# Reordering the per-batch schedule to overlap attention A, the two FFN passes and the next batch's head, with scratch buffers re-aliased to allow it

A Trainium2 kernel in raw Bass, reviewed for correctness before it was run.

## The reference

~~~python
import numpy as np
import jax
import jax.numpy as jnp
def _softmax(x, axis=-1):
    return jax.nn.softmax(x, axis=axis)
def _gelu(x):
    return jax.nn.gelu(x, approximate=True)
def _silu(x):
    return jax.nn.silu(x)
def _sigmoid(x):
    return jax.nn.sigmoid(x)
def _layernorm(x, axis=-1, eps=1e-05):
    m = jnp.mean(x, axis=axis, keepdims=True)
    v = jnp.var(x, axis=axis, keepdims=True)
    return (x - m) / jnp.sqrt(v + eps)
def _scatter_add(tgt, idx, src, axis=0):
    return tgt.at[idx].add(src)
def _segment_sum(src, seg, n):
    return jax.ops.segment_sum(src, seg, n)
kernel_name = 'mk_hybrid_d1_jaxref_r8_6378d1'
def setup_inputs(seed: int=0):
    np.random.seed(seed)
    _w = jnp.asarray
    def _L0_attn_a_setup():
        import jax, jax.numpy as jnp
        import numpy as np
        HDC_DIM = 512
        N_HEADS = 4
        HEAD_DIM = HDC_DIM // N_HEADS
        def _ste_sign(w):
            alpha = jnp.mean(jnp.abs(w), axis=-1, keepdims=True)
            hard = alpha * jnp.sign(w)
            hard = jnp.where(hard == 0, alpha, hard)
            return jax.lax.stop_gradient(hard - w) + w
        key = jax.random.key(seed)
        kx, kq, kk, kv = jax.random.split(key, 4)
        B, T = (4, 256)
        x = jax.random.normal(kx, (B, T, HDC_DIM), dtype=jnp.float32)
        bv_q = jax.random.normal(kq, (N_HEADS, HEAD_DIM), dtype=jnp.float32) * 0.02
        bv_k = jax.random.normal(kk, (N_HEADS, HEAD_DIM), dtype=jnp.float32) * 0.02
        bv_v = jax.random.normal(kv, (N_HEADS, HEAD_DIM), dtype=jnp.float32) * 0.02
        return {'x': x, 'bv_q': bv_q, 'bv_k': bv_k, 'bv_v': bv_v}
    _L0_attn_a_in = _L0_attn_a_setup()
    def _L0_attn_b_setup():
        import math
        import jax, jax.numpy as jnp
        import numpy as np
        NUM_HEADS = 32
        HIDDEN = 512
        HEAD_DIM = HIDDEN // NUM_HEADS
        NEG_INF = -1e+30
        def _alibi_slopes(n: int) -> jnp.ndarray:
            cp2 = 2 ** math.floor(math.log2(n))
            base = 2.0 ** (-2.0 ** (-(math.log2(cp2) - 3)))
            slopes = base ** np.arange(1, cp2 + 1, dtype=np.float64)
            if cp2 != n:
                extra_base = 2.0 ** (-2.0 ** (-(math.log2(2 * cp2) - 3)))
                rem = min(cp2, n - cp2)
                extra = extra_base ** np.arange(1, 1 + 2 * rem, 2, dtype=np.float64)
                slopes = np.concatenate([slopes, extra])
            return jnp.asarray(slopes, dtype=jnp.float32)
        key = jax.random.key(seed)
        k1, k2, k3 = jax.random.split(key, 3)
        B, S = (2, 256)
        hidden_states = jax.random.normal(k1, (B, S, HIDDEN), dtype=jnp.float32)
        Wqkv = jax.random.normal(k2, (HIDDEN, NUM_HEADS * HEAD_DIM + 2 * HEAD_DIM), dtype=jnp.float32) * 0.02
        Wo = jax.random.normal(k3, (HIDDEN, HIDDEN), dtype=jnp.float32) * 0.02
        return {'hidden_states': hidden_states, 'Wqkv': Wqkv, 'Wo': Wo}
    _L0_attn_b_in = _L0_attn_b_setup()
    def _L0_ffn_setup():
        import jax, jax.numpy as jnp
        import numpy as np
        @jax.custom_vjp
        def ste_sign(w):
            return jnp.sign(w)
        def _ste_fwd(w):
            return (jnp.sign(w), w)
        def _ste_bwd(w, g):
            mask = ((w > -1) & (w < 1)).astype(g.dtype)
            return (g * mask,)
        ste_sign.defvjp(_ste_fwd, _ste_bwd)
        key = jax.random.key(seed)
        k = jax.random.split(key, 6)
        B, S, H, O, E = (4, 256, 512, 512, 8)
        return {'x': jax.random.normal(k[0], (B, S, H), dtype=jnp.float32), 'weight': jax.random.normal(k[1], (O, H), dtype=jnp.float32) * 0.02, 'bias': jax.random.normal(k[2], (O,), dtype=jnp.float32) * 0.02, 'gate_w': jax.random.normal(k[3], (E, H), dtype=jnp.float32) * 0.02, 'in_channel_scale': jax.random.normal(k[4], (E, H), dtype=jnp.float32), 'out_channel_scale': jax.random.normal(k[5], (E, O), dtype=jnp.float32)}
    _L0_ffn_in = _L0_ffn_setup()
    _d = {'L0_attn_a_x': _L0_attn_a_in['x'], 'L0_attn_a_bv_q': _L0_attn_a_in['bv_q'], 'L0_attn_a_bv_k': _L0_attn_a_in['bv_k'], 'L0_attn_a_bv_v': _L0_attn_a_in['bv_v'], 'L0_attn_b_Wqkv': _L0_attn_b_in['Wqkv'], 'L0_attn_b_Wo': _L0_attn_b_in['Wo'], 'L0_ffn_weight': _L0_ffn_in['weight'], 'L0_ffn_bias': _L0_ffn_in['bias'], 'L0_ffn_gate_w': _L0_ffn_in['gate_w'], 'L0_ffn_in_channel_scale': _L0_ffn_in['in_channel_scale'], 'L0_ffn_out_channel_scale': _L0_ffn_in['out_channel_scale']}
    _x0 = _d['L0_attn_a_x']
    _d['L0_attn_a_x'] = jax.random.normal(jax.random.fold_in(jax.random.key(seed), 1), (2, 1024, 512), dtype=_x0.dtype)
    del _x0
    return _d
def reference(L0_attn_a_x, L0_attn_a_bv_q, L0_attn_a_bv_k, L0_attn_a_bv_v, L0_attn_b_Wqkv, L0_attn_b_Wo, L0_ffn_weight, L0_ffn_bias, L0_ffn_gate_w, L0_ffn_in_channel_scale, L0_ffn_out_channel_scale):
    def _L0_attn_a_ref(x, bv_q, bv_k, bv_v):
        import jax, jax.numpy as jnp
        import numpy as np
        HDC_DIM = 512
        N_HEADS = 4
        HEAD_DIM = HDC_DIM // N_HEADS
        def _ste_sign(w):
            alpha = jnp.mean(jnp.abs(w), axis=-1, keepdims=True)
            hard = alpha * jnp.sign(w)
            hard = jnp.where(hard == 0, alpha, hard)
            return jax.lax.stop_gradient(hard - w) + w
        B, T, D = x.shape
        H, HD = (N_HEADS, HEAD_DIM)
        scale = HD ** (-0.5)
        q_bind = _ste_sign(bv_q)
        k_bind = _ste_sign(bv_k)
        v_bind = _ste_sign(bv_v)
        xh = x.reshape(B, T, H, HD)
        Q = xh * q_bind
        K = xh * k_bind
        V = xh * v_bind
        scores = jnp.einsum('bthd,bshd->bhts', Q, K) * scale
        causal = jnp.tril(jnp.ones((T, T), dtype=bool))
        attn = jnp.where(causal, jax.nn.sigmoid(scores * 4.0), 0.0)
        out = jnp.einsum('bhts,bshd->bthd', attn, V)
        return out.reshape(B, T, D)
    def _L0_attn_b_ref(hidden_states, Wqkv, Wo):
        import math
        import jax, jax.numpy as jnp
        import numpy as np
        NUM_HEADS = 32
        HIDDEN = 512
        HEAD_DIM = HIDDEN // NUM_HEADS
        NEG_INF = -1e+30
        def _alibi_slopes(n: int) -> jnp.ndarray:
            cp2 = 2 ** math.floor(math.log2(n))
            base = 2.0 ** (-2.0 ** (-(math.log2(cp2) - 3)))
            slopes = base ** np.arange(1, cp2 + 1, dtype=np.float64)
            if cp2 != n:
                extra_base = 2.0 ** (-2.0 ** (-(math.log2(2 * cp2) - 3)))
                rem = min(cp2, n - cp2)
                extra = extra_base ** np.arange(1, 1 + 2 * rem, 2, dtype=np.float64)
                slopes = np.concatenate([slopes, extra])
            return jnp.asarray(slopes, dtype=jnp.float32)
        B, S, H = hidden_states.shape
        nH, d = (NUM_HEADS, HEAD_DIM)
        scale = d ** (-0.5)
        qkv = hidden_states @ Wqkv
        q = qkv[..., :nH * d].reshape(B, S, nH, d)
        k = qkv[..., nH * d:nH * d + d]
        v = qkv[..., nH * d + d:]
        scores = jnp.einsum('bqhd,bkd->bhqk', q, k) * scale
        pos_q = jnp.arange(S)[:, None]
        pos_k = jnp.arange(S)[None, :]
        slopes = _alibi_slopes(nH)
        alibi = slopes[:, None, None] * (pos_k - pos_q).astype(jnp.float32)
        causal = pos_k <= pos_q
        scores = jnp.where(causal[None, None], scores + alibi[None], NEG_INF)
        probs = jax.nn.softmax(scores, axis=-1)
        attn = jnp.einsum('bhqk,bkd->bqhd', probs, v).reshape(B, S, H)
        return attn @ Wo
    def _L0_ffn_ref(x, weight, bias, gate_w, in_channel_scale, out_channel_scale):
        import jax, jax.numpy as jnp
        import numpy as np
        @jax.custom_vjp
        def ste_sign(w):
            return jnp.sign(w)
        def _ste_fwd(w):
            return (jnp.sign(w), w)
        def _ste_bwd(w, g):
            mask = ((w > -1) & (w < 1)).astype(g.dtype)
            return (g * mask,)
        ste_sign.defvjp(_ste_fwd, _ste_bwd)
        B, S, H = x.shape
        xf = x.reshape(-1, H)
        router_logits = xf @ gate_w.T
        routing = jax.nn.softmax(router_logits.astype(jnp.float32), axis=1).astype(x.dtype)
        in_scale = routing @ in_channel_scale
        out_scale = routing @ out_channel_scale
        wb = ste_sign(weight)
        out = xf * in_scale @ wb.T * out_scale + bias
        return out.reshape(B, S, -1)
    x = L0_attn_a_x
    x = x + _L0_attn_a_ref(_layernorm(x, axis=-1), L0_attn_a_bv_q, L0_attn_a_bv_k, L0_attn_a_bv_v)
    x = x + _L0_ffn_ref(_layernorm(x, axis=-1), L0_ffn_weight, L0_ffn_bias, L0_ffn_gate_w, L0_ffn_in_channel_scale, L0_ffn_out_channel_scale)
    x = x + _L0_attn_b_ref(_layernorm(x, axis=-1), L0_attn_b_Wqkv, L0_attn_b_Wo)
    x = x + _L0_ffn_ref(_layernorm(x, axis=-1), L0_ffn_weight, L0_ffn_bias, L0_ffn_gate_w, L0_ffn_in_channel_scale, L0_ffn_out_channel_scale)
    return x
_drawn_inputs = setup_inputs
def setup_inputs(seed=0):
    import zlib
    import numpy as np
    out = dict(_drawn_inputs(seed))
    spreads = {}
    factors = {'L0_attn_a_bv_q': 24.415,
     'L0_attn_a_bv_k': 23.875,
     'L0_attn_b_Wqkv': 3.28,
     'L0_attn_b_Wo': 3.368,
     'L0_ffn_bias': 7.441}
    for name, (base, spread) in spreads.items():
        noise = np.random.default_rng([zlib.crc32(name.encode()), seed]).standard_normal(out[name].shape)
        drawn = base * np.exp(spread * noise) if base else spread * noise
        out[name] = jnp.asarray(drawn.astype(out[name].dtype))
    for name, factor in factors.items():
        out[name] = (out[name] * factor).astype(out[name].dtype)
    return out
~~~

## The kernel before

This version passed the check below.

Parts that the change does not touch are left out, as marked.

~~~python
from contextlib import ExitStack
import numpy as np
import concourse.bass as bass
import concourse.mybir as mybir
F32 = mybir.dt.float32
F32R = mybir.dt.float32r
BF16 = mybir.dt.bfloat16
ALU = mybir.AluOpType
ACT = mybir.ActivationFunctionType
AX = mybir.AxisListType
B, T, D = 2, 1024, 512
P = 128
NT = T // P
KT = D // P
CH = 512
NC = T // CH
TPC = CH // P
HA = 4
HB, DH = 32, 16
HP = P // 2
G = HB // 2
GQ = 4
QR = 32
E = 8
EPS = 1e-5
NEG = -1e30
R_SLOPE, R_OFF, R_MAX = 3 * DH, 3 * DH + 2, 3 * DH + 4
NFIX = HP - R_SLOPE
NQS = 3
RS = 64
NPAIR = 3
NPB = 6
WORK = 2 * HA * T + 4 * TPC * CH
NKST = sum(2 * P * (a + 1) for a in range(NT // 2))
LEAD = 4
MAX_RATE = 3
MOVE_BEHIND = 4
TAIL_AT = 54
LAG = 2
def plan():
    units, events, count = [], [], {"act": 0, "dve": 0}
    def unit(who, kind, *args):
        count[who] += 1
        units.append(dict(kind=kind, args=args, who=who, order=count[who], k=len(units), slot=len(units) % NPAIR))
        events.append(("unit", units[-1]))
    def step(kind, *args):
        events.append((kind,) + args)
    def norm(b, l, c, stats=TPC):
        for t in range(TPC * (c + 1) - stats, TPC * (c + 1)):
            step("stats", b, l, t)
        step("norm", b, l, c)
    def turn(b, l, c):
        for t in range(TPC * c, TPC * (c + 1), 2):
            unit("act", "turn", b, l, t)
    def outs(b, f, *tiles):
        for t in tiles:
            unit("dve", "out", b, f, t)
            if f == 1 and t % 2 == 1:
                step("store", b, t - 1)
    def head(b):
        norm(b, 0, 0)
        turn(b, 0, 0)
        step("qT", b, 0)
    head(0)
    for b in range(B):
        norm(b, 0, 1)
        for m in range(NC * HA):
            c, h = divmod(m, HA)
            if m == 2:
                turn(b, 0, 1)
                step("qT", b, 1)
            for i in range(0, TPC * (c + 1), 2):
                unit("act", "sig", b, m, i)
            if m >= 1:
                step("weigh", b, m - 1)
            if m == HA + 1:
                norm(b, 1, 0)
        turn(b, 1, 0)
        unit("dve", "logits", b, 0, 0)
        step("weigh", b, NC * HA - 1)
        step("soft", b, 0, 0)
        norm(b, 1, 1)
        unit("act", "rT", b, 0, 0)
        unit("dve", "ins", b, 0, 0, 0)
        unit("dve", "ins", b, 0, 0, 1)
        turn(b, 1, 1)
        unit("dve", "logits", b, 0, 1)
        outs(b, 0, 0, 1)
        step("soft", b, 0, 1)
        outs(b, 0, 2)
        unit("act", "rT", b, 0, 1)
        outs(b, 0, 3)
        unit("dve", "ins", b, 0, 1, 0)
        unit("dve", "ins", b, 0, 1, 1)
        outs(b, 0, 4)
        norm(b, 2, 0)
        outs(b, 0, 5, 6)
        turn(b, 2, 0)
        outs(b, 0, 7)
        norm(b, 2, 1)
        for c in range(NC):
            if c == 1:
                turn(b, 2, 1)
            unit("dve", "q", b, c, 0)
            unit("dve", "q", b, c, 1)
            unit("act", "k", b, c)
            unit("act", "v", b, c)
            if c == 0:
                step("stack", b, 0)
                step("stack", b, 1)
        tail = [lambda: norm(b, 3, 0), lambda: turn(b, 3, 0), lambda: unit("dve", "logits", b, 1, 0),
                lambda: step("soft", b, 1, 0), lambda: step("stats", b, 3, TPC),
                lambda: unit("act", "rT", b, 1, 0),
                lambda: unit("dve", "ins", b, 1, 0, 0), lambda: unit("dve", "ins", b, 1, 0, 1),
                lambda: outs(b, 1, 0), lambda: outs(b, 1, 1),
                lambda: step("stats", b, 3, TPC + 1)]
        group = 0
        for e in softmax_events():
            if e[0] == "unit":
                unit("act" if e[1] == "exp" else "dve", e[1], b, *e[2:])
                if e[1] == "mt" and e[2] == 1:
                    step("stack", b, 2)
                if e[1] == "mt" and e[2] == MOVE_BEHIND:
                    step("stack", b, 3)
            else:
                step(e[0], b, *e[1:])
                group += 1
                if group > TAIL_AT and tail:
                    tail.pop(0)()
        assert not tail
        outs(b, 1, 2)
        norm(b, 3, 1, TPC - 2)
        outs(b, 1, 3)
        turn(b, 3, 1)
        unit("dve", "logits", b, 1, 1)
        step("soft", b, 1, 1)
        unit("act", "rT", b, 1, 1)
        unit("dve", "ins", b, 1, 1, 0)
        unit("dve", "ins", b, 1, 1, 1)
        outs(b, 1, 4, 5)
        if b + 1 < B:
            head(b + 1)
        outs(b, 1, 6, 7)
    return units, events
def softmax_events():
    groups = [(qt, half, kt) for qt in range(NT) for half in range(2) for kt in range(qt + 1)]
    extra = [[] for _ in groups]
    at, room_left = len(groups), 0
    first = []
    for qt in reversed(range(NT)):
        start = qt * (qt + 1) - LEAD
        if at > start:
            at, room_left = start, MAX_RATE
        us = [("mt", qt)] + [("max", qt, c, g) for c in reversed(range(qt // TPC + 1)) for g in reversed(range(G))]
        for u in us:
            if room_left == 0:
                at, room_left = at - 1, MAX_RATE
            (extra[at] if at >= 0 else first).insert(0, ("unit",) + u)
            if u[0] == "max":
                room_left -= 1
    ev = first
    waiting = []
    for n, (qt, half, kt) in enumerate(groups):
# ... lines 164 to 182 left out
def put_off(ev):
    out, late = [], []
    for e in ev:
# ... lines 186 to 189 left out
        if e[0] == "pv":
# ... lines 191 to 193 left out
            late = [x for x in late if x[0] > 0]
    return out + [x[1] for x in late]
def build(nc, x_in, bv_q, bv_k, bv_v, wqkv_in, wo_in, w_in, bias_in, gate_in, ics_in, ocs_in, cq_in, ramp_in, out):
    units, events = plan()
    with ExitStack() as ctx:
        def sb(name, shape, dt=F32):
            return ctx.enter_context(nc.sbuf_tensor(name, shape, dt))
        def psum(name, shape, dt=F32):
            return ctx.enter_context(nc.psum_tensor(name, shape, dt))
        def sem(name):
            return ctx.enter_context(nc.semaphore(name))
        x = sb("x", [P, NT, D])
        xnT = sb("xnT", [P, KT, T])
        h_split = sb("h_split", [P, 2, KT, CH], F32R)
        h_hi, h_lo = h_split[:, 0, :, :], h_split[:, 1, :, :]
        with nc.sbuf_tensor("xn", [P, NT, D], F32) as xn:
            pass
        qT_hi = sb("qT_hi", [P, NC, KT, CH], F32R)
        qT_lo = h_split
        with nc.sbuf_tensor("work", [P, WORK], F32) as work:
            pass
        qs = sb("qs", [P, NQS, G, 2 * P], F32R)
        pb = sb("pb", [P, NPB, 2, CH])
        kst_all = sb("kst_all", [P, 2, NKST], F32R)
        qs_words = qs[:, :, :, :].bitcast(F32)
        wqkv = sb("wqkv", [P, KT, HB * DH + 2 * DH])
        wk = sb("wk", [P, KT, 2, HP])
        wo = sb("wo", [P, KT, D])
        wT = sb("wT", [P, KT, D], F32R)
        narrow = sb("narrow", [P, T + 2 * D], F32R)
        rT = narrow[0:RS, 0:T]
# ... lines 225 to 256 left out
        rec = sb("rec", [P, 2, HB // 2])
        def area(at, *shape):
            n = int(np.prod(shape))
            names = "abcd"[:len(shape)]
            v = work[:, at:at + n]
            if len(shape) > 1:
                v = v.rearrange(f"p ({' '.join(names)}) -> p {' '.join(names)}", **dict(zip(names[1:], shape[1:])))
            return v
        qT = area(0, HA, T)
        aw = area(HA * T, 2, 2 * TPC, CH)
        va = area(HA * T + 2 * 2 * TPC * CH, NT, D)
        in_xn = xn[:, TPC:2 * TPC, :].rearrange("p (a b) n -> p a b n", a=2)
        hf = [[area(0, 2, 2, CH), area(4 * CH, 2, 2, CH)], [in_xn, area(HA * T, 2, 2, CH)]]
        osb_work = area(HA * T + 4 * CH, 2, D)
        osb = [[osb_work, osb_work], [xn[:, 0:2, :], osb_work]]
        wraw = area(0, KT, D)
        wsg = area(KT * D, KT, D)
        at = 2 * KT * D
        bv, hard, bsg, bdf, bnd = (area(at + 3 * P * i, 3, P)[0:HA] for i in range(5))
        at += 15 * P
        qks = area(at, P)[0:HA]
        sel = area(at + P, HA, P)[0:HA]
        gate = area(at + P + D, D)[0:E]
        bias1 = area(at + P + 2 * D, D)[0:1]
        scale_raw = area(at + P + 3 * D, 2, D)[0:RS]
        scale_lo = area(at + P + 5 * D, 2, D)[0:RS]
        at += 2 * D
        cq_raw = area(at + P + 5 * D, G, P)[P - 4 * NFIX:P]
        assert at + P + 5 * D + G * P <= WORK
        kst = [kst_all[:, :, P * a * (a + 1):P * (a + 1) * (a + 2)] for a in range(NT // 2)]
        keys = pb[:, NPB - 1, :, :].rearrange("p a b -> p (a b)")
        otS = xnT[:, 0:2, CH:T]
        attT = xnT[:, 2, CH:T]
        att = xnT[:, 3, CH:T]
        pair = [psum(f"pair{i}", [P, 2, CH]) for i in range(NPAIR)]
        aux = [psum(f"aux{i}", [P, CH]) for i in range(2)]
        w_in_sem = sem("w_in_sem")
        x_loaded = [sem(f"x_loaded{i}") for i in range(NT // 2)]
        bind_loaded = sem("bind_loaded")
        small_loaded = sem("small_loaded")
# ... lines 297 to 333 left out
        halves_zeroed = sem("halves_zeroed")
        stack_moved = [sem(f"stack_moved{i}") for i in range(NT // 2)]
        max_split = sem("max_split")
        max_ready = sem("max_ready")
        max_moved = [sem(f"max_moved{i}") for i in range(2)]
        pv_done = sem("pv_done")
        ot_ready = sem("ot_ready")
        rec_ready = sem("rec_ready")
        block = ctx.enter_context(nc.Block())
        LN = 4
        def took_at(u):
            return took[u["who"]], u["order"]
        unit_of = {(u["kind"],) + u["args"]: u for u in units}
        def turned(b, l, t):
            return took_at(unit_of["turn", b, l, t - t % 2])
        def norm_index(b, l, c):
            return (LN * b + l) * NC + c
        def ffn_index(b, f, c):
            return (2 * b + f) * NC + c
        def tile_index(b, f, t):
            return (2 * b + f) * NT + t
        def last_max(b, qt):
            return unit_of["max", b, qt, qt // TPC, G - 1]
        def last_exp(b, qt):
            return unit_of["exp", b, qt, 1, qt, 1]
        exp_list = {b: [u for u in units if u["kind"] == "exp" and u["args"][0] == b] for b in range(B)}
        exp_index = {u["k"]: n for b in range(B) for n, u in enumerate(exp_list[b])}
        PV_PER = sum(2 * (q + 1) for q in range(NT))
        MASKS = TPC
        def pv_index(b, qt, half, kt):
            return b * PV_PER + qt * (qt + 1) + half * (qt + 1) + kt
        def diag_widths(c, i):
            return max(i * P - c * CH, 0)
        @block.sync
        def _(eng):
            xv = x_in.rearrange("b (t p) d -> b p t d", p=P)
            ov = out.rearrange("b (t p) d -> b p t d", p=P)
            def move_stack(b, a):
# ... lines 372 to 375 left out
                    eng.wait_ge(filled, last_exp(b, 2 * (a - NQS) + 1)["k"] + 1)
                for j in range(2):
                    r = j * HP + R_SLOPE
                    for i in range(2):
                        at = (2 * i + j) * NFIX
                        eng.dma_start(qs_words[r:r + NFIX, a % NQS, :, i * P:(i + 1) * P],
                                      cq[at:at + NFIX, :, :].bitcast(F32)).then_inc(stack_moved[a], 16)
                lo = a % 2 * 2 * P
                for hh in range(8):
                    for part, q in enumerate((qT_hi, qT_lo, qT_hi)):
                        r = hh % 2 * HP + part * DH
                        g = hh // 2 * GQ
                        eng.dma_start(qs_words[r:r + DH, a % NQS, g:g + GQ, :],
                                      q[hh * DH:(hh + 1) * DH, a // 2, :, lo:lo + 2 * P].bitcast(F32)
                                      ).then_inc(stack_moved[a], 16)
            for t in range(0, NT, 2):
                eng.dma_start(x[:, t:t + 2, :], xv[0, :, t:t + 2, :]).then_inc(x_loaded[t // 2], 16)
            for e in events:
                if e[0] == "stack":
                    move_stack(*e[1:])
                elif e[0] == "store":
                    _, b, t = e
                    eng.wait_ge(xf_added, tile_index(b, 1, t + 1) + 1)
# ... lines 399 to 402 left out
                elif e[0] == "unit" and e[1]["kind"] == "mt":
                    b, qt = e[1]["args"]
                    eng.wait_ge(*took_at(e[1]))
                    for j in range(2):
                        for n, m in enumerate((mT_hi, mT_lo)):
                            r = j * HP + R_MAX + n
                            eng.dma_start(qs_words[r:r + 1, qt // 2 % NQS, :, qt % 2 * P:(qt % 2 + 1) * P],
# ... lines 410 to 413 left out
        def _(eng):
# ... lines 415 to 434 left out
            eng.wait_ge(pads_ready, 3)
            eng.memset(vb[:, :, DH:DH + 1], 1.0).then_inc(pads_ready, 1)
            eng.memset(scale_raw, 0.0).then_inc(pads_ready, 1)
            def pad_weights():
# ... lines 439 to 443 left out
            def after_norm(b, l, c):
# ... lines 445 to 448 left out
                for t in range(TPC):
                    tile = TPC * c + t
                    if l == 0:
                        eng.wait_ge(setup_out, 2)
                        eng.wait_ge(xn_ready, n * TPC + t + 1)
                        eng.tensor_tensor(va[:, tile, :], xn[:, tile, :], vbc[:, :], ALU.mult).then_inc(va_ready, 1)
                    if l in (1, 3):
                        eng.wait_ge(setup_out, 3)
                        eng.wait_ge(xn_ready, n * TPC + t + 1)
                        eng.tensor_tensor(x[:, tile, :], x[:, tile, :], bias_bc[:, :], ALU.add).then_inc(biased, 1)
            def mask(u):
                b, m, i0 = u["args"]
# ... lines 461 to 468 left out
            def stack_keys(b, c):
                eng.wait_ge(keys_step, 4 * (b * NC + c + 1))
                for a in (2 * c, 2 * c + 1):
                    n_k = 2 * P * (a + 1)
# ... lines 473 to 486 left out
        def _(eng):
# ... lines 488 to 510 left out
            for e in events:
# ... lines 512 to 514 left out
                    eng.wait_ge(*took_at(unit_of["logits", b, f, c]))
                    eng.activation(lexp[:, mine, :], lsub[:, mine, :], ACT.Exp).then_inc(exp_ready, 1)
                if e[0] != "unit":
                    continue
                u = e[1]
                kind, args, bank = u["kind"], u["args"], pair[u["slot"]]
                if kind in ("turn", "sig", "rT", "out", "q", "k", "v", "exp"):
                    eng.wait_ge(filled, u["k"] + 1)
                if kind == "turn":
                    t = args[2]
                    eng.activation(xnT[:, :, t * P:(t + 2) * P], bank[:, :, :].rearrange("p a (b q) -> p (a b) q", b=2),
                                   ACT.Copy).then_inc(act_took, 1)
                elif kind == "sig":
                    b, m, i = args
                    c = m // HA
                    if m >= 2 and i == 0:
                        eng.wait_ge(av_done, b * HA * NC + m - 1)
                    if i + 1 < TPC * c:
                        eng.activation(aw[:, m % 2, i:i + 2, :], bank[:, :, :], ACT.Sigmoid).then_inc(act_took, 1)
                    else:
                        w0, w1 = diag_widths(c, i), diag_widths(c, i + 1)
                        eng.activation(aw[:, m % 2, i, w0:CH], bank[:, 0, w0:CH], ACT.Sigmoid)
                        eng.activation(aw[:, m % 2, i + 1, w1:CH], bank[:, 1, w1:CH], ACT.Sigmoid).then_inc(act_took, 1)
                elif kind == "rT":
                    c = args[2]
                    eng.activation(rT[:, c * CH:(c + 1) * CH], bank[0:RS, 0, :], ACT.Copy).then_inc(act_took, 1)
                elif kind == "ins":
                    b, f, c, kp = args
                    eng.wait_ge(*took_at(u))
                    if c >= 1 and kp == 0:
                        eng.wait_ge(filled, unit_of["out", b, f, TPC * c - 1]["k"] + 1)
                    eng.activation(h_hi[:, 2 * kp:2 * kp + 2, :], hf[f][c][:, kp, :, :], ACT.Copy).then_inc(hi_ready, 1)
                elif kind == "out":
                    b, f, t = args
                    if t % TPC >= 2:
                        eng.wait_ge(xf_added, tile_index(b, f, t - 2) + 1)
                    eng.activation(osb[f][t // TPC][:, t % 2, :], bank[:, 1, :], ACT.Copy).then_inc(os_ready, 1)
                elif kind == "q":
                    b, c, kp = args
                    eng.activation(qT_hi[:, c, 2 * kp:2 * kp + 2, :], bank[:, :, :], ACT.Copy).then_inc(qT_split, 1)
                elif kind == "k":
                    b, c = args
                    eng.activation(keys[:, c * CH:(c + 1) * CH], bank[:, 0, :], ACT.Copy,
                                   scale=float(DH) ** -0.5).then_inc(act_took, 1)
                elif kind == "v":
                    b, c = args
                    eng.activation(vb[:, TPC * c:TPC * (c + 1), 0:DH],
                                   bank[:, 0, 0:TPC * DH].rearrange("p (t d) -> p t d", d=DH), ACT.Copy
                                   ).then_inc(act_took, 1)
                elif kind == "exp":
                    b, n = args[0], exp_index[u["k"]]
                    if n == NPB - 1:
                        eng.wait_ge(kst_ready, (b + 1) * NT)
                    if n >= NPB:
                        _, qt, half, kt, _ = exp_list[b][n - NPB]["args"]
                        eng.wait_ge(pv_done, pv_index(b, qt, half, kt) + 1)
                    eng.activation(pb[:, n % NPB, :, :], bank[:, :, :], ACT.Exp).then_inc(act_took, 1)
        @block.tensor
        def _(eng):
            def room(u):
                if u["k"] >= NPAIR:
                    eng.wait_ge(*took_at(units[u["k"] - NPAIR]))
            eng.wait_ge(const_ready, 11)
            eng.wait_ge(bind_step, 7)
            eng.transpose(aux[0][:, 0:HA], qks[:, :], ident[0:HA, 0:HA]).then_inc(setup_pe, 1)
            for h in range(HA):
                mm = eng.matmul(aux[1][:, h * P:(h + 1) * P], sel[:, h, :], bnd[:, 2, :], start=True, stop=True)
            mm.then_inc(setup_pe, 1)
            eng.wait_ge(small_loaded, 32)
            eng.matmul(pair[0][:, 0, :], ones1[:, :], bias1[:, :], start=True, stop=True).then_inc(setup_pe, 1)
            for kt in range(KT):
                mm = eng.transpose(pair[0][:, 1, kt * E:(kt + 1) * E], gate[:, kt * P:(kt + 1) * P], ident[0:E, 0:E])
            mm.then_inc(setup_pe, 1)
            eng.wait_ge(sign_ready, 1)
            for kt in range(KT):
                for o in range(KT):
                    mm = eng.transpose(pair[1 + kt // 2][:, kt % 2, o * P:(o + 1) * P], wsg[:, o, kt * P:(kt + 1) * P],
                                       ident[:, :])
                mm.then_inc(setup_pe, 1)
            eng.wait_ge(setup_out, 4 + KT)
            def weigh(b, m):
                c, h = divmod(m, HA)
                n = b * HA * NC + m
# ... lines 598 to 602 left out
                for t in range(TPC * c, TPC * c + TPC):
                    lo = (t - TPC * c) * P
                    for i in range(t + 1):
                        mm = eng.matmul(aux[n % 2][:, lo:lo + P], aw[:, m % 2, i, lo:lo + P],
                                        va[:, i, h * P:(h + 1) * P], start=(i == 0), stop=(i == t))
                mm.then_inc(av_done, 1)
            def pv(b, qt, half, kt):
                if kt == 0 and qt * 2 + half >= 2:
                    eng.wait_ge(ot_ready, (b * NT + qt) * 2 + half - 1)
                for gp in range(2):
                    u = unit_of["exp", b, qt, half, kt, gp]
                    eng.wait_ge(*took_at(u))
                    for i in range(2):
                        j = 2 * gp + i
                        mm = eng.matmul(aux[half][j * QR:(j + 1) * QR, :], vb[:, kt, :],
                                        pb[:, exp_index[u["k"]] % NPB, i, :], start=(kt == 0), stop=(kt == qt),
                                        tile_position=(0, j * QR))
                mm.then_inc(pv_done, 1)
            for e in events:
                if e[0] == "weigh":
# ... lines 623 to 631 left out
                if kind == "turn":
                    _, l, t0 = args
                    for t in (t0, t0 + 1):
                        eng.wait_ge(xn_ready, (LN * b + l) * NT + t + 1)
                        for kt in range(KT):
                            at = (kt % 2 * 2 + t - t0) * P
                            mm = eng.transpose(bank[:, kt // 2, at:at + P], xn[:, t, kt * P:(kt + 1) * P], ident[:, :])
                elif kind == "sig":
                    _, m, i0 = args
                    c, h = divmod(m, HA)
                    eng.wait_ge(qT_ready, (b * NC + c) * HA + h + 1)
                    for i in (i0, i0 + 1):
                        w = diag_widths(c, i)
                        mm = eng.matmul(bank[:, i - i0, w:CH], xnT[:, h, i * P:(i + 1) * P],
                                        qT[:, h, c * CH + w:(c + 1) * CH], start=True, stop=True)
                elif kind == "logits":
                    _, f, c = args
                    for t in range(TPC):
                        tile = TPC * c + t
                        eng.wait_ge(*turned(b, 2 * f + 1, tile))
                        for kt in range(KT):
                            mm = eng.matmul(bank[:, 0, t * E:(t + 1) * E], xnT[:, kt, tile * P:(tile + 1) * P],
                                            gateT[:, kt, :], start=(kt == 0), stop=(kt == KT - 1))
                elif kind == "rT":
                    _, f, c = args
                    eng.wait_ge(soft_step, 6 * ffn_index(b, f, c) + 6)
                    for t in range(TPC):
                        mm = eng.transpose(bank[0:RS, 0, t * P:(t + 1) * P], rstk[:, TPC * c + t, :], ident[:, :])
                elif kind == "ins":
                    _, f, c, kp = args
                    eng.wait_ge(*took_at(unit_of["rT", b, f, c]))
                    for i in range(2):
                        k = 2 * kp + i
                        mm = eng.matmul(bank[:, i, :], scales[:, 0, k * P:(k + 1) * P], rT[:, c * CH:(c + 1) * CH],
                                        start=True, stop=True)
                elif kind == "out":
                    _, f, t = args
                    eng.wait_ge(lo_ready, 2 * ffn_index(b, f, t // TPC) + 2)
                    eng.matmul(bank[:, 1, :], rT[:, t * P:(t + 1) * P], scales[:, 1, :], start=True, stop=True)
                    parts = [(h, kt) for h in (h_hi, h_lo) for kt in range(KT)]
                    for m, (h, kt) in enumerate(parts):
                        mm = eng.matmul(bank[:, 0, :], h[:, kt, t % TPC * P:(t % TPC + 1) * P], wT[:, kt, :],
# ... lines 674 to 696 left out
                elif kind == "max":
# ... lines 698 to 701 left out
                    eng.wait_ge(kst_ready, b * NT + 2 * (qt // 2) + 2)
                    eng.wait_ge(stack_moved[qt // 2], 16 * 28 * (b + 1))
                    for i in range(2):
                        mm = eng.matmul(bank[:, i, 0:w], qs[:, qt // 2 % NQS, g, qt % 2 * P:(qt % 2 + 1) * P],
# ... lines 706 to 716 left out
                elif kind == "exp":
                    _, qt, half, kt, gp = args
                    g = (2 * half + gp) * GQ
                    eng.wait_ge(max_moved[qt % 2], 16 * 4 * ((b * NT + qt) // 2 + 1))
                    eng.wait_ge(*took_at(unit_of["v", b, NC - 1]))
                    for i in range(2):
                        mm = eng.matmul(bank[:, i, :], kst[qt // 2][:, i, kt * P:(kt + 1) * P],
# ... lines 724 to 740 left out
                elif kind == "wo":
                    _, qt = args
                    eng.wait_ge(*took_at(unit_of["tt", b, qt]))
                    for kt in range(KT):
                        mm = eng.matmul(bank[:, 0, :], attT[:, kt * P:(kt + 1) * P], wo[:, kt, :],
                                        start=(kt == 0), stop=(kt == KT - 1))
                mm.then_inc(filled, 1)
        @block.vector
        def _(eng):
# ... lines 750 to 752 left out
            eng.tensor_reduce(alpha[:, :], bv[:, :, :], AX.X, ALU.add, apply_absolute_value=True).then_inc(bind_step, 1)
            eng.tensor_scalar(bsg[:, :, :], bv[:, :, :], 0.0, 2.0, ALU.is_ge, ALU.mult).then_inc(bind_step, 1)
            eng.wait_ge(bind_step, 2)
            eng.tensor_scalar(alpham[:, :], alpha[:, :], 1.0 / P, None, ALU.mult).then_inc(bind_step, 1)
            eng.wait_ge(bind_step, 3)
            eng.scalar_tensor_tensor(out=hard[:, :, :], in0=bsg[:, :, :], scalar=-1.0,
                                     in1=alpham[:, :].unsqueeze(2).to_broadcast([HA, 3, P]),
                                     op0=ALU.add, op1=ALU.mult).then_inc(bind_step, 1)
            eng.wait_ge(bind_step, 4)
            eng.tensor_tensor(bdf[:, :, :], hard[:, :, :], bv[:, :, :], ALU.subtract).then_inc(bind_step, 1)
# ... lines 763 to 765 left out
            eng.scalar_tensor_tensor(out=qks[:, :], in0=bnd[:, 0, :], scalar=4.0 * float(P) ** -0.5,
                                     in1=bnd[:, 1, :], op0=ALU.mult, op1=ALU.mult).then_inc(bind_step, 1)
            eng.wait_ge(setup_pe, 1)
            eng.tensor_copy(wqk[:, :], aux[0][:, 0:HA]).then_inc(setup_out, 1)
# ... lines 770 to 787 left out
            def tile_ready(b, l, t):
                if l == 0:
                    eng.wait_ge(x_loaded[t // 2], 16 * (b + 1))
                elif l == 1:
                    eng.wait_ge(xa_added, b * HA * NC + HA * (t // TPC + 1))
                elif l == 2:
                    eng.wait_ge(xf_added, tile_index(b, 0, t) + 1)
                else:
                    eng.wait_ge(*took_at(unit_of["wo", b, t]))
            def norm(b, l, c):
                n = norm_index(b, l, c)
                tiles = range(TPC * c, TPC * (c + 1))
# ... lines 800 to 805 left out
                if l == 3:
                    for a in (2 * c, 2 * c + 1):
                        eng.wait_ge(stack_moved[a], 16 * 28 * (b + 1))
                eng.wait_ge(ln_rstd, n + 1)
                for t in tiles:
                    eng.tensor_scalar(xn[:, t, :], x[:, t, :], mv[:, t, 0:1], rstd[:, t:t + 1],
                                      ALU.subtract, ALU.mult).then_inc(xn_ready, 1)
            def route(b, f, c):
                n = ffn_index(b, f, c)
# ... lines 815 to 820 left out
                eng.tensor_tensor(rt[:, mine, :], lexp[:, mine, :],
                                  lrec[:, mine].unsqueeze(2).to_broadcast([P, TPC, E]), ALU.mult).then_inc(soft_step, 1)
                eng.wait_ge(soft_step, 6 * n + 4)
                eng.tensor_copy(rt_hi[:, mine, :], rt[:, mine, :]).then_inc(rt_split, 1)
# ... lines 825 to 831 left out
            for e in events:
# ... lines 833 to 838 left out
                elif e[0] == "qT":
                    _, b, c = e
                    eng.wait_ge(*turned(b, 0, TPC * c + TPC - 1))
                    for h in range(HA):
                        eng.tensor_scalar(qT[:, h, c * CH:(c + 1) * CH], xnT[:, h, c * CH:(c + 1) * CH],
                                          wqk[:, h:h + 1], None, ALU.mult).then_inc(qT_ready, 1)
                elif e[0] == "weigh":
                    _, b, m = e
# ... lines 847 to 868 left out
                if kind == "logits":
# ... lines 870 to 872 left out
                    eng.tensor_reduce(lmax[:, mine], lg, AX.X, ALU.max).then_inc(soft_step, 1)
                    eng.wait_ge(soft_step, 6 * ffn_index(b, f, c) + 1)
                    eng.tensor_tensor(lsub[:, mine, :], lg, lmax[:, mine].unsqueeze(2).to_broadcast([P, TPC, E]),
                                      ALU.subtract).then_inc(dve_took, 1)
                elif kind == "ins":
                    _, f, c, kp = args
                    if f == 1 and c == 0 and kp == 0:
                        for a in range(NT // 2):
                            eng.wait_ge(stack_moved[a], 16 * 28 * (b + 1))
                    eng.tensor_tensor(hf[f][c][:, kp, :, :], bank[:, :, :],
                                      xnT[:, 2 * kp:2 * kp + 2, c * CH:(c + 1) * CH], ALU.mult).then_inc(dve_took, 1)
                    eng.wait_ge(hi_ready, 2 * ffn_index(b, f, c) + kp + 1)
                    eng.tensor_tensor(h_lo[:, 2 * kp:2 * kp + 2, :], hf[f][c][:, kp, :, :],
                                      h_hi[:, 2 * kp:2 * kp + 2, :].bitcast(F32), ALU.subtract).then_inc(lo_ready, 1)
                elif kind == "out":
                    _, f, t = args
                    n = tile_index(b, f, t)
                    o = osb[f][t // TPC][:, t % 2, :]
                    eng.wait_ge(os_ready, n + 1)
                    eng.tensor_tensor(o, bank[:, 0, :], o, ALU.mult).then_inc(dve_took, 1)
                    eng.wait_ge(*took_at(u))
                    eng.wait_ge(biased, n + 1)
                    eng.tensor_tensor(x[:, t, :], o, x[:, t, :], ALU.add).then_inc(xf_added, 1)
                elif kind == "q":
                    _, c, kp = args
                    eng.wait_ge(qT_split, (b * NC + c) * 2 + kp + 1)
                    eng.tensor_tensor(qT_lo[:, c, 2 * kp:2 * kp + 2, :], bank[:, :, :],
                                      qT_hi[:, c, 2 * kp:2 * kp + 2, :].bitcast(F32), ALU.subtract
                                      ).then_inc(dve_took, 1)
                elif kind == "k":
                    _, c = args
                    cols = slice(c * CH, (c + 1) * CH)
                    eng.wait_ge(*took_at(u))
                    for n, r in enumerate((QR, HP + QR)):
                        eng.tensor_copy(kst[-1][r:r + DH, n, cols], keys[r:r + DH, cols]).then_inc(keys_step, 1)
                        eng.wait_ge(keys_step, 4 * (b * NC + c) + 2 * n + 1)
                        eng.tensor_tensor(keys[r:r + DH, cols], keys[r:r + DH, cols],
                                          kst[-1][r:r + DH, n, cols].bitcast(F32), ALU.subtract).then_inc(keys_step, 1)
                elif kind == "max":
                    _, qt, c, g = args
                    w = min(CH, (qt + 1) * P - c * CH)
                    o = mx[:, qt % 2, c, :] if qt >= TPC else nmx[:, qt % 2, :]
                    if 2 <= qt < TPC and g == 0:
                        eng.wait_ge(filled, unit_of["mt", b, qt - 2]["k"] + 1)
                    o = o.rearrange("p (j g) -> p j g", j=2)[:, :, g]
                    eng.tensor_reduce(o, bank[:, :, 0:w], AX.X, ALU.max, negate=True).then_inc(dve_took, 1)
                    if c == qt // TPC and g == G - 1 and qt >= TPC:
                        eng.wait_ge(*took_at(u))
# ... lines 921 to 923 left out
                elif kind == "mt":
# ... lines 925 to 929 left out
                    eng.tensor_tensor(mT_lo[:, qt % 2, :], bank[0:HB, 0, 0:P], mT_hi[:, qt % 2, :].bitcast(F32),
                                      ALU.subtract).then_inc(dve_took, 1)
                elif kind == "ot":
                    _, qt, half = args
                    o = bank[:, 0, :].rearrange("p (h d) -> p h d", d=QR)
                    eng.reciprocal(rec[:, half, :].unsqueeze(2), o[:, :, DH:DH + 1]).then_inc(rec_ready, 1)
                    eng.wait_ge(rec_ready, (b * NT + qt) * 2 + half + 1)
                    if qt > 0 and half == 0:
                        eng.wait_ge(filled, unit_of["tt", b, qt - 1]["k"] + 1)
                    eng.tensor_tensor(att[:, half * D // 2:(half + 1) * D // 2].rearrange("p (h d) -> p h d", d=DH),
                                      o[:, :, 0:DH], rec[:, half, :].unsqueeze(2).to_broadcast([P, HB // 2, DH]),
                                      ALU.mult).then_inc(dve_took, 1)
                elif kind == "tt":
                    _, qt = args
                    if qt > 0:
                        eng.wait_ge(filled, unit_of["wo", b, qt - 1]["k"] + 1)
                    eng.tensor_copy(attT[:, :], bank[:, 0, :]).then_inc(dve_took, 1)
                elif kind == "wo":
                    _, qt = args
                    eng.tensor_tensor(x[:, qt, :], bank[:, 0, :], x[:, qt, :], ALU.add).then_inc(dve_took, 1)
def split12(v):
    hi = (((v.view(np.uint32) + np.uint32(0x800)) >> np.uint32(12)) << np.uint32(12)).view(np.float32)
# ... lines 952 to 969 left out
_INS = ["L0_attn_a_x", "L0_attn_a_bv_q", "L0_attn_a_bv_k", "L0_attn_a_bv_v", "L0_attn_b_Wqkv", "L0_attn_b_Wo",
        "L0_ffn_weight", "L0_ffn_bias", "L0_ffn_gate_w", "L0_ffn_in_channel_scale", "L0_ffn_out_channel_scale"]
def kernel(**inputs):
# ... lines 973 to 978 left out
    args = [nc.dram_tensor(n, a.shape, mybir.dt.from_np(a.dtype), kind="ExternalInput").ap() for n, a in arrays.items()]
    out = nc.dram_tensor("out_0_dram", (B, T, D), F32, kind="ExternalOutput").ap()
# ... lines 981 to 984 left out
~~~

## The change

The plan is rearranged so that the first FFN half runs inside the last heads of attention A, the query projection and the first query stacks start before the second FFN half has finished, and the next batch's first norm, transposes and head start inside the current batch's last FFN half. To make room, the transposed norm of layer 1 half 0 gets its own area `xnT_early`, and the low query part of half 0 gets `q_early` in the same words, which later become `pb` slots 4 and 5. The FFN scratch `hf` and `osb` moves partly into `xn`, partly into areas of `work` that are free at both uses, and `keys` moves to `pb` slot 3. Extra waits on the stack DMAs guard the first exponentials that reuse the early area.

~~~diff
--- before.py
+++ after.py
@@ -29,14 +29,15 @@
 NQS = 3
 RS = 64
 NPAIR = 3
 NPB = 6
-WORK = 2 * HA * T + 4 * TPC * CH
+WORK = 2 * HA * T + 4 * TPC * CH + KT * CH
 NKST = sum(2 * P * (a + 1) for a in range(NT // 2))
 LEAD = 4
 MAX_RATE = 3
 MOVE_BEHIND = 4
 TAIL_AT = 54
+KEYS_AT = 3
 LAG = 2
 def plan():
     units, events, count = [], [], {"act": 0, "dve": 0}
     def unit(who, kind, *args):
@@ -60,61 +61,67 @@
     def head(b):
         norm(b, 0, 0)
         turn(b, 0, 0)
         step("qT", b, 0)
-    head(0)
-    for b in range(B):
-        norm(b, 0, 1)
-        for m in range(NC * HA):
-            c, h = divmod(m, HA)
-            if m == 2:
-                turn(b, 0, 1)
-                step("qT", b, 1)
+    def attn_a(b, first, last):
+        for m in range(first, last):
+            c = m // HA
             for i in range(0, TPC * (c + 1), 2):
                 unit("act", "sig", b, m, i)
             if m >= 1:
                 step("weigh", b, m - 1)
-            if m == HA + 1:
-                norm(b, 1, 0)
+    head(0)
+    norm(0, 0, 1)
+    attn_a(0, 0, 1)
+    for b in range(B):
+        attn_a(b, 1, 2)
+        if b > 0:
+            norm(b, 0, 1)
+        attn_a(b, 2, 3)
+        turn(b, 0, 1)
+        step("qT", b, 1)
+        attn_a(b, 3, HA + 1)
+        norm(b, 1, 0)
+        attn_a(b, HA + 1, HA + 2)
         turn(b, 1, 0)
         unit("dve", "logits", b, 0, 0)
-        step("weigh", b, NC * HA - 1)
         step("soft", b, 0, 0)
-        norm(b, 1, 1)
+        attn_a(b, HA + 2, HA + 3)
         unit("act", "rT", b, 0, 0)
         unit("dve", "ins", b, 0, 0, 0)
         unit("dve", "ins", b, 0, 0, 1)
+        attn_a(b, HA + 3, NC * HA)
+        outs(b, 0, 0, 1)
+        step("weigh", b, NC * HA - 1)
+        norm(b, 1, 1)
+        outs(b, 0, 2, 3)
         turn(b, 1, 1)
         unit("dve", "logits", b, 0, 1)
-        outs(b, 0, 0, 1)
         step("soft", b, 0, 1)
-        outs(b, 0, 2)
+        norm(b, 2, 0)
         unit("act", "rT", b, 0, 1)
-        outs(b, 0, 3)
         unit("dve", "ins", b, 0, 1, 0)
         unit("dve", "ins", b, 0, 1, 1)
-        outs(b, 0, 4)
-        norm(b, 2, 0)
-        outs(b, 0, 5, 6)
         turn(b, 2, 0)
-        outs(b, 0, 7)
+        unit("dve", "q", b, 0, 0)
+        unit("dve", "q", b, 0, 1)
+        step("stack", b, 0)
+        step("stack", b, 1)
+        outs(b, 0, *range(TPC, NT))
         norm(b, 2, 1)
-        for c in range(NC):
-            if c == 1:
-                turn(b, 2, 1)
-            unit("dve", "q", b, c, 0)
-            unit("dve", "q", b, c, 1)
-            unit("act", "k", b, c)
-            unit("act", "v", b, c)
-            if c == 0:
-                step("stack", b, 0)
-                step("stack", b, 1)
+        unit("act", "k", b, 0)
+        unit("act", "v", b, 0)
+        turn(b, 2, 1)
+        unit("dve", "q", b, 1, 0)
+        unit("dve", "q", b, 1, 1)
+        unit("act", "k", b, 1)
+        unit("act", "v", b, 1)
         tail = [lambda: norm(b, 3, 0), lambda: turn(b, 3, 0), lambda: unit("dve", "logits", b, 1, 0),
                 lambda: step("soft", b, 1, 0), lambda: step("stats", b, 3, TPC),
                 lambda: unit("act", "rT", b, 1, 0),
                 lambda: unit("dve", "ins", b, 1, 0, 0), lambda: unit("dve", "ins", b, 1, 0, 1),
                 lambda: outs(b, 1, 0), lambda: outs(b, 1, 1),
-                lambda: step("stats", b, 3, TPC + 1)]
+                lambda: step("stats", b, 3, TPC + 1), lambda: outs(b, 1, 2), lambda: outs(b, 1, 3)]
         group = 0
         for e in softmax_events():
             if e[0] == "unit":
                 unit("act" if e[1] == "exp" else "dve", e[1], b, *e[2:])
@@ -127,21 +134,20 @@
                 group += 1
                 if group > TAIL_AT and tail:
                     tail.pop(0)()
         assert not tail
-        outs(b, 1, 2)
         norm(b, 3, 1, TPC - 2)
-        outs(b, 1, 3)
+        if b + 1 < B:
+            head(b + 1)
         turn(b, 3, 1)
         unit("dve", "logits", b, 1, 1)
         step("soft", b, 1, 1)
+        if b + 1 < B:
+            attn_a(b + 1, 0, 1)
         unit("act", "rT", b, 1, 1)
         unit("dve", "ins", b, 1, 1, 0)
         unit("dve", "ins", b, 1, 1, 1)
-        outs(b, 1, 4, 5)
-        if b + 1 < B:
-            head(b + 1)
-        outs(b, 1, 6, 7)
+        outs(b, 1, *range(TPC, NT))
     return units, events
 def softmax_events():
     groups = [(qt, half, kt) for qt in range(NT) for half in range(2) for kt in range(qt + 1)]
     extra = [[] for _ in groups]
@@ -208,11 +214,14 @@
         h_hi, h_lo = h_split[:, 0, :, :], h_split[:, 1, :, :]
         with nc.sbuf_tensor("xn", [P, NT, D], F32) as xn:
             pass
         qT_hi = sb("qT_hi", [P, NC, KT, CH], F32R)
-        qT_lo = h_split
         with nc.sbuf_tensor("work", [P, WORK], F32) as work:
             pass
+        with nc.sbuf_tensor("before_early", [P, WORK - KT * CH], F32):
+            with nc.sbuf_tensor("q_early", [P, KT, CH], F32R) as q_early:
+                pass
+        qT_lo = [q_early, h_lo]
         qs = sb("qs", [P, NQS, G, 2 * P], F32R)
         pb = sb("pb", [P, NPB, 2, CH])
         kst_all = sb("kst_all", [P, 2, NKST], F32R)
         qs_words = qs[:, :, :, :].bitcast(F32)
@@ -265,11 +274,11 @@
         qT = area(0, HA, T)
         aw = area(HA * T, 2, 2 * TPC, CH)
         va = area(HA * T + 2 * 2 * TPC * CH, NT, D)
         in_xn = xn[:, TPC:2 * TPC, :].rearrange("p (a b) n -> p a b n", a=2)
-        hf = [[area(0, 2, 2, CH), area(4 * CH, 2, 2, CH)], [in_xn, area(HA * T, 2, 2, CH)]]
-        osb_work = area(HA * T + 4 * CH, 2, D)
-        osb = [[osb_work, osb_work], [xn[:, 0:2, :], osb_work]]
+        hf = [in_xn, area(HA * T + TPC * CH, 2, 2, CH)]
+        osb = [xn[:, 0:2, :], area(HA * T + 3 * TPC * CH, 2, D)]
+        xnT_early = area(2 * HA * T + 4 * TPC * CH, KT, CH)
         wraw = area(0, KT, D)
         wsg = area(KT * D, KT, D)
         at = 2 * KT * D
         bv, hard, bsg, bdf, bnd = (area(at + 3 * P * i, 3, P)[0:HA] for i in range(5))
@@ -283,9 +292,9 @@
         at += 2 * D
         cq_raw = area(at + P + 5 * D, G, P)[P - 4 * NFIX:P]
         assert at + P + 5 * D + G * P <= WORK
         kst = [kst_all[:, :, P * a * (a + 1):P * (a + 1) * (a + 2)] for a in range(NT // 2)]
-        keys = pb[:, NPB - 1, :, :].rearrange("p a b -> p (a b)")
+        keys = pb[:, KEYS_AT, :, :].rearrange("p a b -> p (a b)")
         otS = xnT[:, 0:2, CH:T]
         attT = xnT[:, 2, CH:T]
         att = xnT[:, 3, CH:T]
         pair = [psum(f"pair{i}", [P, 2, CH]) for i in range(NPAIR)]
@@ -345,8 +354,10 @@
             return took[u["who"]], u["order"]
         unit_of = {(u["kind"],) + u["args"]: u for u in units}
         def turned(b, l, t):
             return took_at(unit_of["turn", b, l, t - t % 2])
+        def norm_T(l, c):
+            return xnT_early if (l, c) == (1, 0) else xnT[:, :, c * CH:(c + 1) * CH]
         def norm_index(b, l, c):
             return (LN * b + l) * NC + c
         def ffn_index(b, f, c):
             return (2 * b + f) * NC + c
@@ -381,13 +392,13 @@
                         eng.dma_start(qs_words[r:r + NFIX, a % NQS, :, i * P:(i + 1) * P],
                                       cq[at:at + NFIX, :, :].bitcast(F32)).then_inc(stack_moved[a], 16)
                 lo = a % 2 * 2 * P
                 for hh in range(8):
-                    for part, q in enumerate((qT_hi, qT_lo, qT_hi)):
+                    for part, q in enumerate((qT_hi[:, a // 2, :, :], qT_lo[a // 2], qT_hi[:, a // 2, :, :])):
                         r = hh % 2 * HP + part * DH
                         g = hh // 2 * GQ
                         eng.dma_start(qs_words[r:r + DH, a % NQS, g:g + GQ, :],
-                                      q[hh * DH:(hh + 1) * DH, a // 2, :, lo:lo + 2 * P].bitcast(F32)
+                                      q[hh * DH:(hh + 1) * DH, :, lo:lo + 2 * P].bitcast(F32)
                                       ).then_inc(stack_moved[a], 16)
             for t in range(0, NT, 2):
                 eng.dma_start(x[:, t:t + 2, :], xv[0, :, t:t + 2, :]).then_inc(x_loaded[t // 2], 16)
             for e in events:
@@ -520,10 +531,11 @@
                 kind, args, bank = u["kind"], u["args"], pair[u["slot"]]
                 if kind in ("turn", "sig", "rT", "out", "q", "k", "v", "exp"):
                     eng.wait_ge(filled, u["k"] + 1)
                 if kind == "turn":
-                    t = args[2]
-                    eng.activation(xnT[:, :, t * P:(t + 2) * P], bank[:, :, :].rearrange("p a (b q) -> p (a b) q", b=2),
+                    _, l, t = args
+                    at = t % TPC * P
+                    eng.activation(norm_T(l, t // TPC)[:, :, at:at + 2 * P], bank[:, :, :].rearrange("p a (b q) -> p (a b) q", b=2),
                                    ACT.Copy).then_inc(act_took, 1)
                 elif kind == "sig":
                     b, m, i = args
                     c = m // HA
@@ -542,14 +554,14 @@
                     b, f, c, kp = args
                     eng.wait_ge(*took_at(u))
                     if c >= 1 and kp == 0:
                         eng.wait_ge(filled, unit_of["out", b, f, TPC * c - 1]["k"] + 1)
-                    eng.activation(h_hi[:, 2 * kp:2 * kp + 2, :], hf[f][c][:, kp, :, :], ACT.Copy).then_inc(hi_ready, 1)
+                    eng.activation(h_hi[:, 2 * kp:2 * kp + 2, :], hf[c][:, kp, :, :], ACT.Copy).then_inc(hi_ready, 1)
                 elif kind == "out":
                     b, f, t = args
                     if t % TPC >= 2:
                         eng.wait_ge(xf_added, tile_index(b, f, t - 2) + 1)
-                    eng.activation(osb[f][t // TPC][:, t % 2, :], bank[:, 1, :], ACT.Copy).then_inc(os_ready, 1)
+                    eng.activation(osb[t // TPC][:, t % 2, :], bank[:, 1, :], ACT.Copy).then_inc(os_ready, 1)
                 elif kind == "q":
                     b, c, kp = args
                     eng.activation(qT_hi[:, c, 2 * kp:2 * kp + 2, :], bank[:, :, :], ACT.Copy).then_inc(qT_split, 1)
                 elif kind == "k":
@@ -562,10 +574,13 @@
                                    bank[:, 0, 0:TPC * DH].rearrange("p (t d) -> p t d", d=DH), ACT.Copy
                                    ).then_inc(act_took, 1)
                 elif kind == "exp":
                     b, n = args[0], exp_index[u["k"]]
-                    if n == NPB - 1:
+                    if n == KEYS_AT:
                         eng.wait_ge(kst_ready, (b + 1) * NT)
+                    if n in (NPB - 2, NPB - 1):
+                        eng.wait_ge(stack_moved[0], 16 * 28 * (b + 1))
+                        eng.wait_ge(stack_moved[1], 16 * 28 * (b + 1))
                     if n >= NPB:
                         _, qt, half, kt, _ = exp_list[b][n - NPB]["args"]
                         eng.wait_ge(pv_done, pv_index(b, qt, half, kt) + 1)
                     eng.activation(pb[:, n % NPB, :, :], bank[:, :, :], ACT.Exp).then_inc(act_took, 1)
@@ -649,9 +664,9 @@
                     for t in range(TPC):
                         tile = TPC * c + t
                         eng.wait_ge(*turned(b, 2 * f + 1, tile))
                         for kt in range(KT):
-                            mm = eng.matmul(bank[:, 0, t * E:(t + 1) * E], xnT[:, kt, tile * P:(tile + 1) * P],
+                            mm = eng.matmul(bank[:, 0, t * E:(t + 1) * E], norm_T(2 * f + 1, c)[:, kt, t * P:(t + 1) * P],
                                             gateT[:, kt, :], start=(kt == 0), stop=(kt == KT - 1))
                 elif kind == "rT":
                     _, f, c = args
                     eng.wait_ge(soft_step, 6 * ffn_index(b, f, c) + 6)
@@ -878,26 +893,26 @@
                     _, f, c, kp = args
                     if f == 1 and c == 0 and kp == 0:
                         for a in range(NT // 2):
                             eng.wait_ge(stack_moved[a], 16 * 28 * (b + 1))
-                    eng.tensor_tensor(hf[f][c][:, kp, :, :], bank[:, :, :],
-                                      xnT[:, 2 * kp:2 * kp + 2, c * CH:(c + 1) * CH], ALU.mult).then_inc(dve_took, 1)
+                    eng.tensor_tensor(hf[c][:, kp, :, :], bank[:, :, :],
+                                      norm_T(2 * f + 1, c)[:, 2 * kp:2 * kp + 2, :], ALU.mult).then_inc(dve_took, 1)
                     eng.wait_ge(hi_ready, 2 * ffn_index(b, f, c) + kp + 1)
-                    eng.tensor_tensor(h_lo[:, 2 * kp:2 * kp + 2, :], hf[f][c][:, kp, :, :],
+                    eng.tensor_tensor(h_lo[:, 2 * kp:2 * kp + 2, :], hf[c][:, kp, :, :],
                                       h_hi[:, 2 * kp:2 * kp + 2, :].bitcast(F32), ALU.subtract).then_inc(lo_ready, 1)
                 elif kind == "out":
                     _, f, t = args
                     n = tile_index(b, f, t)
-                    o = osb[f][t // TPC][:, t % 2, :]
+                    o = osb[t // TPC][:, t % 2, :]
                     eng.wait_ge(os_ready, n + 1)
                     eng.tensor_tensor(o, bank[:, 0, :], o, ALU.mult).then_inc(dve_took, 1)
                     eng.wait_ge(*took_at(u))
                     eng.wait_ge(biased, n + 1)
                     eng.tensor_tensor(x[:, t, :], o, x[:, t, :], ALU.add).then_inc(xf_added, 1)
                 elif kind == "q":
                     _, c, kp = args
                     eng.wait_ge(qT_split, (b * NC + c) * 2 + kp + 1)
-                    eng.tensor_tensor(qT_lo[:, c, 2 * kp:2 * kp + 2, :], bank[:, :, :],
+                    eng.tensor_tensor(qT_lo[c][:, 2 * kp:2 * kp + 2, :], bank[:, :, :],
                                       qT_hi[:, c, 2 * kp:2 * kp + 2, :].bitcast(F32), ALU.subtract
                                       ).then_inc(dve_took, 1)
                 elif kind == "k":
                     _, c = args
~~~

## The check

The check is the build for the chip, then a run in the instruction-level simulator with its race detector on. The run must end, and the outputs must be finite and agree with the reference within bounds. The ways it can end:

A. it passes
B. a data race: two accesses to the same memory (SBUF, PSUM or DRAM) that nothing orders, a PSUM bank conflict among them
C. a semaphore race: a wait that different increments can meet, or an increment or clear that is not ordered with a wait and can change what the wait sees
D. deadlock or hang: instructions wait on each other for ever, whether the build finds the cycle, the simulator stops, or the run times out
E. NaN or inf turns up in an output or on the way
F. wrong values: finite, but they differ from the reference by more than the check allows
G. a read of memory that was never written or still holds another tile's data, or an access out of bounds
H. the build refuses the kernel: no space, an operand or instruction that the hardware rules do not allow, or a check of the builder such as low-precision accumulation
I. the chip stops the program with an error

## The review, before the run

**Address map, in words per partition from the base of `work`.**
- `WORK` is 18432. `qs` takes 0..12288 in slots of 4096, and `pb` takes 12288..18432 in slots of 1024.
- `q_early` and `xnT_early` both start at 16384, exactly `pb` slots 4 and 5. `keys` is 15360..16384, which is `pb` slot 3 and `va` tiles 6 and 7.
- `aw` is 4096..12288. `hf[1]` is 6144..8192, which is `aw[:,0,4:8]`. `osb[1]` is 10240..11264, which is `aw[:,1,4:6]` and lies in `qs` slot 2.
- `qT_hi` covers `xn` word for word. Setup scratch ends at 11776.

**The triple alias at 16384.**
- ACT writes `xnT_early` at `turn(b,1,0)`. PE logits and DVE `ins(b,0,0)` read it, and DVE `q(b,0)` overwrites it later in DVE order.
- The stack DMAs 0 and 1 read `q_early`. Exponentials 4 and 5 wait `stack_moved[0]` and `stack_moved[1]` at `16 * 28 * (b + 1)`. Each stack issues 4 + 24 = 28 DMAs, so the counts match.

**`keys` over `va`.** The ACT copy waits `filled` of the `k` unit, which PE issues after `weigh(b,7)`. The guard moved with the slot: `if n == KEYS_AT` waits `kst_ready`.

**`xn` as scratch in FFN 0.**
- `ins(b,0,0)` overwrites `xn[4:8]`. GpSimd read those tiles for `va`, and `weigh(b,4)`, earlier on PE, needs all eight `va` tiles. `turn(b,0,1)` is earlier too.
- `norm(b,1,1)` comes after DVE has passed `hi_ready` and the low subtraction.
- `osb[0]` is overwritten by `norm(b,2,0)`, whose stats wait `xf_added` of tiles 0 to 3.

**Early stacks.**
- Slots 0 and 1 replace `qT`, `aw[:,0]` and `hf[1]`. Their last readers precede `q(b,0)` on PE and DVE.
- `outs(b,0,4..7)` then use `osb[1]` in slot 2. Stack 2 fills that slot only after `q(b,1)`, later on DVE.
- `q(b,0)` no longer writes `h_split`, so the pending outs keep their `h_hi` and `h_lo`. `q(b,1)` writes `h_lo` after those outs, and `ins(b,1,0)` waits all four stacks.

**Next batch's head.**
- `norm(b+1,0,0)` writes `xn[0:4]` after outs 0 to 3, which are now in the tail. Stores 0 and 2 therefore precede its `x_loaded` waits.
- `turn(b,3,1)` reads only `xn[4:8]` and writes only the upper half of `xnT`.
- `sig(b+1,0)` writes 4096..6144, below `hf[1]`. `sig(b+1,1)` writes 8192..10240, below `osb[1]`.
- `va` tiles 0 to 3 replace `pb` slots 0 and 1. `xn_ready` there follows `wo(7)`, hence every `pv`.

**Counts.**
- The norms still run in `norm_index` order, so the `xn_ready`, `ln_rstd`, `biased` and `va_ready` thresholds hold.
- The `ffn_index` and `tile_index` orders are kept, so `hi_ready`, `lo_ready`, `os_ready` and `xf_added` hold.
- `norm(b,1,0)` follows `weigh(b,3)`, so `xa_added` reaches 8b+4.
- The tail has 13 items and 18 groups lie past `TAIL_AT`, so the assert holds.

**Deadlock.** Every visible wait points to an event earlier in the plan or to the same event on another engine. The ACT wait for `out(b,f,3)` precedes `ins(b,f,1,0)` in both passes.

**Build and numerics.**
- The slices keep their shapes: `[16,4,256]` for the stacks, `[P,2,512]` for `ins`. The temporary allocations fit the envelope used later. PSUM is unchanged at eight banks.
- The arithmetic is unchanged, and both early buffers are fully written before they are read.

**Least trust.** The hidden lines at the start of `norm`, `after_norm` and `move_stack`. A wait there that assumes `turn(b,3,1)` precedes the next head would deadlock, but the data dependencies make such a wait unnecessary.

Chances: A 0.81, B 0.08, C 0.01, D 0.05, E 0.01, F 0.02, G 0.01, H 0.01, I 0.00.

Forecast: A

## The result

The version passed the check.

## Which parts matter

Each of these was run through the same check:

- the change without its part at lines 524 to 568 (from `t = args[2]`) of the kernel before: was refused by the build ("IndexError: too many indices for AP: access pattern is 3-dimensional, but 4 were indexed /   line 992, in kernel: build(nc, *args, out) /   line 497, in build: @block.scalar")
- the change without its part at lines 653 to 899 (from `mm = eng.matmul(bank[:, 0, t * E:(t + 1) * E], xnT[:, kt, tile * P:(ti`) of the kernel before: was refused by the build ("IndexError: too many indices for AP: access pattern is 3-dimensional, but 4 were indexed /   line 996, in kernel: build(nc, *args, out) /   line 763, in build: @block.vector")

## Why

The build was accepted, the run ended, the race detector was silent and the outputs agreed with the reference. The code on the page gives the reasons below. The faults described as what would have happened were not run.

**Layer 1, half 0, transposed early.** `turn(b, 1, 0)` now follows head 5 of attention A (heads are counted by `m` here: two halves of four heads). Heads 6 and 7 still read all eight tiles of `xnT` in the `sig` matmuls, the lower half included. `norm_T` therefore sends this one transpose to `xnT_early`, and logits and `ins` read it through the same function. Writing it to `xnT[:, :, 0:CH]` would have given heads 6 and 7 the wrong keys.

**The shared words 16384 to 18432.** `xnT_early`, then `q_early`, then `pb` slots 4 and 5 live there.
- `q(b, 0)` writes `q_early` on DVE after `ins(b, 0, 0)` has read `xnT_early` on DVE.
- Stacks 0 and 1 read `q_early`. Each has 4 + 8·3 = 28 DMAs, so `16 * 28 * (b + 1)` is the full count.
- ACT waits for both counts under `if n in (NPB - 2, NPB - 1)`, before exponentials 4 and 5 write.

**`keys`.** It had to leave slot 5. In slot 3 it covers `va` tiles 6 and 7. PE issues the `k` unit after `weigh(b, 7)`, and ACT waits for `filled` of that unit. The guard moved along as `if n == KEYS_AT`. A guard left at `NPB - 1` would let exponential 3 overwrite `keys` with no visible wait for the full `kst_ready` count before it.

**`h_split`.** `q(b, 0)` now precedes `outs(b, 0, 4..7)`, which still read `h_hi` and `h_lo`. The old `qT_lo = h_split` would have put half 0 on top of `h_hi`. The new list uses `q_early` for half 0. Half 1 uses `h_lo`, written only after those outs in PE order.

**FFN scratch against the next batch.** `sig(b+1, 0)` writes words 4096 to 6144 before `ins(b, 1, 1)` runs, and `weigh(b+1, 0)` reads them afterwards. The old `area(HA * T, 2, 2, CH)` was that same range. The new `hf[1]` starts at 6144 and `osb[1]` at 10240, each clear of the first two heads.

**The next head.** `norm(b+1, 0, 0)` waits for `x_loaded`. That load reuses `x` tiles whose stores wait for `xf_added` of outs 0 to 3. Outs 2 and 3 were moved into the tail, ahead of the head. Behind it, DVE would have stood at the head's `x_loaded` wait with those outs later in its own queue: the makings of a deadlock. The head's transpose then overwrites the lower half of `xnT`. Its `xn_ready` comes from DVE after DVE finished `ins(b, 1, 0)`, the last reader on that engine.

**The tail.** 72 groups with `TAIL_AT = 54` leave 18 places for 13 items, and the build passed `assert not tail`.

The two runs with a part left out failed in the build with `IndexError: too many indices for AP: access pattern is 3-dimensional, but 4 were indexed`, first in the scalar block, then in the vector block. That fits the old `hf[f][c][:, kp, :, :]` applied to the new flat `hf`. They show that the consumers must follow the new layout. They test neither the aliases nor the order.

The evidence does not settle whether the two new `stack_moved` waits are needed, since the `max` matmuls also wait for stacks. Nor does it show the waits in the lines left out, such as those at the start of `move_stack` and `norm`.

## On a chip

The simulator pass does not show that the new order is faster. It puts the router's `ACT.Exp` between the sigmoids of heads 5 and 6, and the Trainium skill, "ScalarE: Activation LUTs", lists exp and sigmoid as anchors of different table sets and gives about 2.66 µs for each switch on trn2. The accuracy of those functions on silicon is also not shown by the run.

## The review in hindsight

The forecast of a pass was right. What decided it was the address map in words, which put `q_early`, `xnT_early` and `pb` slots 4 and 5 on the same range, followed by an ordering for each of the two handovers within a batch. The count of 28 DMAs for each stack closed the only reader on that range that is not a compute engine.

The coverage had at least two gaps. The review did not say why `xnT_early` is needed, namely that heads 6 and 7 still read the lower half of `xnT` after `turn(b, 1, 0)`. It also checked `turn(b, 3, 1)` against the next head, but did not follow the head's own transpose into the lower half of `xnT` past its last readers, logits and `ins(b, 1, 0)`. The first holds by the separate area and the second by visible order, so neither gap changed the verdict.

## What to carry to other kernels

When a schedule moves a step ahead of others, list the buffers the step reads and writes and find every reader and writer it has overtaken; check each for a conflict that calls for a new home or an ordering, and check that an added wait does not stand ahead of the work it waits for. Compute overlaid areas as word ranges, because names such as `keys` and `va` do not show that they coincide. For a DMA reader, compare the wait with the full increment total of every DMA that can be in flight on that semaphore: the Trainium skill, "DMA: Bandwidth & Descriptors", says only the full count means the data has landed. When a container changes nesting, change every consumer on every engine; the runs with parts left out were refused with an index error that fits this.
